# Causal rotary multi-head attention followed by a slot feed-forward block

A Trainium2 kernel in raw Bass, and a series of changes to it. Each change is traced through the code, then its result is given.

The attention block runs one software-pipelined step per head on five engines, with three prologue steps, a `Fori` loop of 16 heads per trip, and a closing range. Projections, scores and value products use float32r operands split into a high and a low part and land in PSUM: `ps_slot` has two halves of two banks each, while `ps_turn` and `ps_y` have two banks each. The scalar engine evacuates and exponentiates, the vector engine takes row maxima and low parts, the Pool engine does part of the rotary work and sums heads, and the sync engine moves rows by DMA. Most hand-overs are semaphores that grow by a fixed amount per head, and most waits compare them with `head.made()`, which is the head number plus one, or with a count built from the head or batch number. The feed-forward block then runs per batch in the same style.

## The inputs

The reference program's inputs, by name, type and shape:

~~~text
L0_attn_x: float32 [8, 1024, 128]
L0_attn_wq: float32 [128, 8, 128]
L0_attn_wk: float32 [128, 8, 128]
L0_attn_wv: float32 [128, 8, 128]
L0_attn_wo: float32 [8, 128, 128]
L0_ffn_gamma_x: float32 [128]
L0_ffn_gamma_slot: float32 [128]
L0_ffn_slot_embeds: float32 [8, 64, 128]
L0_ffn_w1: float32 [128, 512]
L0_ffn_w2: float32 [512, 128]
~~~

## The kernel

This version passes the check below. Parts that the changes do not touch are left out, as marked.

~~~python
from contextlib import ExitStack
import numpy as np
import concourse.bass as bass
from concourse import mybir
P = 128
BANK = 512
ALU = mybir.AluOpType
ACT = mybir.ActivationFunctionType
AX = mybir.AxisListType
F32 = mybir.dt.float32
F32R = mybir.dt.float32r
BF16 = mybir.dt.bfloat16
ROTARY_BASE = 10000.0
MASKED = -1e30
LN_EPS = 1e-5
UNSEEN = 3e38
WQ_HI, WQ_LO, WK_HI, WK_LO = range(4)
class Scope:
    def __init__(self, nc, ctx):
        self.nc, self.ctx = nc, ctx
    def sb(self, name, shape, dt):
        return self.ctx.enter_context(self.nc.sbuf_tensor(name, shape, dt))
    def ps(self, name, shape):
        return self.ctx.enter_context(self.nc.psum_tensor(name, shape, F32))
    def sem(self, name):
        return self.ctx.enter_context(self.nc.semaphore(name))
def matmul_split(pe, out, stat_hi, stat_lo, mov_hi, mov_lo, start, stop):
    pe.matmul(out, stat_hi, mov_hi, start=start, stop=False, skip_group_check=True)
    pe.matmul(out, stat_hi, mov_lo, start=False, stop=False, skip_group_check=True)
    return pe.matmul(out, stat_lo, mov_hi, start=False, stop=stop, skip_group_check=True)
def wait_apart(eng, sem, value, ticks):
    eng.wait_ge(sem, value)
    eng.sem_inc(ticks, 1)
def f32(ap):
    return ap.bitcast(F32)
# ... lines 36 to 42 left out
def prepare_block(nc, x, wq, wk, wv, wo, rope_c, rope_s, kept):
    B, T, M = x.shape
    H = wq.shape[1]
    NT = T // P
# ... lines 47 to 60 left out
        def wvo_made_of(part):
            return kept.wvo[:, part, :, :], ps_w[:, 1, :].rearrange("p (h m) -> p h m", h=H)
# ... lines 63 to 127 left out
TILES = (7, 6, 5, 4, 3, 2, 1, 0)
WIDTH = {t: P * (t + 1) for t in TILES}
PROBS_AT = {t: sum(WIDTH[u] for u in TILES if u > t) for t in TILES}
SLOT_FILLS = {"v": (0, 1), "s32": (1, 1), "k": (2, -1), "q": (3, -1), "s4": (4, 0), "s7": (5, 0),
              "s6": (6, 0), "s5": (7, 0), "s10": (8, 0)}
SLOT_TILES = {"s7": (7,), "s6": (6,), "s5": (5,), "s4": (4,), "s32": (3, 2), "s10": (1, 0)}
NB_SLOT = len(SLOT_FILLS)
TURN_FILLS = {"5b": (0, 1, (5, 4, 6)), "4a": (1, 1, (4, 0, 4)), "7a": (2, 1, (7, 0, 4)), "2": (3, 1, (2, 0, 3)),
              "5a": (4, 1, (5, 0, 4)), "3": (5, 1, (3, 0, 4)), "10": (6, 1, (1, 0, 2), (0, 0, 1)),
              "4b": (7, 0, (4, 4, 5)), "7b": (8, 0, (7, 4, 8)), "6b": (9, 0, (6, 4, 7)), "6a": (10, 0, (6, 0, 4))}
NB_TURN = len(TURN_FILLS)
TURNS_OF_NO_HEAD = 7
X_STEP = 2
class Head:
    def __init__(self, loop, at, heads):
        self.loop, self.at, self.heads = loop, at, heads
        self.par, self.no = at % 2, at % 8
    def step(self, by):
        return Head(self.loop, self.at + by, self.heads)
    def number(self):
        return self.loop * 16 + self.at
    def batch(self):
        return self.loop * 2 + self.at // 8
    def live(self, first=0, end=0):
        return not isinstance(self.loop, int) or first <= self.number() < self.heads + end
    def made(self):
        return self.number() + 1
    def turns(self, name):
        return (self.number() + TURN_FILLS[name][1]) * NB_TURN + (TURN_FILLS[name][0] + 1 - TURNS_OF_NO_HEAD)
def attention_block(nc, x, kept, y_t, inv_rows, B, H, T):
    NT = T // P
    D = P
    heads = B * H
    assert NT == 8 and H == 8 and B % 2 == 0
    with ExitStack() as ctx:
        s = Scope(nc, ctx)
        qk = [[s.sb(f"{n}{i}", [P, 2, T], F32R) for n in "qk"] for i in range(2)]
        v = [s.sb(f"v{i}", [P, 2, NT, 2, D], F32R) for i in range(2)]
        unrot = [s.sb(f"unrot_{n}", [P, T], F32) for n in "qk"]
        rot = [s.sb(f"rot_{n}", [P, T], F32) for n in "qk"]
        swapped = [s.sb(f"swapped_{n}", [P, T], F32) for n in "qk"]
        probs = s.sb("probs", [P, sum(WIDTH.values())], F32)
        pt_low = s.sb("pt_low", [P, 2, 4, BANK], F32R)
        pt_split = s.sb("pt_split", [P, 2, 4, BANK], F32R)
        pt_high = s.sb("pt_high", [P, 2, 4, BANK], F32R)
        inv_b = s.sb("inv_b", [P, T], F32)
        y_head = s.sb("y_head", [P, T], F32)
        y_sum = s.sb("y_sum", [P, T], F32)
        neg_max = s.sb("neg_max", [P, 2, NT], F32)
        sums = s.sb("sums", [P, 2, NT], F32)
        inv = s.sb("inv", [P, 2, NT], F32)
        ident = s.sb("ident1", [P, P], F32)
        causal = s.sb("causal", [P, T], BF16)
        ps_slot = s.ps("ps_slot", [P, 2, T])
        ps_turn = s.ps("ps_turn", [P, 2, BANK])
        ps_y = s.ps("ps_y", [P, 2, BANK])
        consts = s.sem("consts")
        sp_ticks, pool_ticks, dve_ticks = s.sem("sp_ticks"), s.sem("pool_ticks"), s.sem("dve_ticks0")
        x_rows_landed, x_turned, x_hi, x_lo = s.sem("x_rows_landed"), s.sem("x_turned1"), s.sem("x_hi1"), s.sem("x_lo1")
        filled = {name: s.sem(f"filled_{name}") for name in SLOT_FILLS}
        maxed = {t: s.sem(f"maxed{t}") for t in TILES}
        exped = {t: s.sem(f"exped{t}") for t in TILES}
        turned, turn_hi, turn_lo = s.sem("turned"), s.sem("turn_hi"), s.sem("turn_lo")
        raw_made = [s.sem(f"raw_made_{n}") for n in "qk"]
        cos_made = [s.sem(f"cos_made_{n}") for n in "qk"]
        swap_landed = [s.sem(f"swap_landed_{n}") for n in "qk"]
        sin_made = [s.sem(f"sin_made_{n}") for n in "qk"]
        rotated = [s.sem(f"rotated_{n}") for n in "qk"]
        hi_made = [s.sem(f"hi_made_{n}") for n in "qk"]
        lo_made = [s.sem(f"lo_made_{n}") for n in "qk"]
        v_hi, v_lo = s.sem("v_hi"), s.sem("v_lo")
        high_done, split_done, low_done = s.sem("high_done"), s.sem("split_done"), s.sem("low_done")
        inverted, inv_stored, inv_landed = s.sem("inverted"), s.sem("inv_stored"), s.sem("inv_landed")
        y_scaled = [s.sem(f"y_scaled{g}") for g in range(2)]
        y_added, y_stored = s.sem("y_added"), s.sem("y_stored")
        def slot(name, head):
            place, step = SLOT_FILLS[name]
            return ps_slot[:, (head.at + step + place) % 2, :]
        def score_tile(name, head, i):
            t = SLOT_TILES[name][i]
            return slot(name, head)[:, i * BANK:i * BANK + WIDTH[t]]
        def probs_tile(t):
            return probs[:, PROBS_AT[t]:PROBS_AT[t] + WIDTH[t]]
        def turn_bank(name, head):
            return ps_turn[:, (head.at + TURN_FILLS[name][1] + TURN_FILLS[name][0]) % 2, :]
        def turn_views(name, head, part):
            at = 0
            for t, j0, j1 in TURN_FILLS[name][2:]:
                c = (t % 4) * P
                src = turn_bank(name, head)[:, at:at + (j1 - j0) * P].rearrange("p (j c) -> p j c", c=P)
                buf = pt_low if t < 4 else pt_split if j0 == 0 else pt_high
                yield buf[:, part, j0 % 4:j0 % 4 + j1 - j0, c:c + P], src
                at += (j1 - j0) * P
        def v_of(head):
            pair = (head.at + 2) // 2
            tiles = slice(4 * (head.at % 2), 4 * (head.at % 2) + 4)
            return pair % 4 * 2, kept.x_t[pair // 4 % 2], v[pair % 2], tiles
        def steps(eng, step, last):
            for at in range(-2, 1):
                step(Head(0, at, heads))
            with eng.Fori(0, heads // 16 - 1) as loop:
                for at in range(1, 17):
                    step(Head(loop, at, heads))
            for at in range(1, last + 1):
                step(Head(heads // 16 - 1, at, heads))
        def loads_x(head):
            return head.no == X_STEP and head.live() and (not isinstance(head.loop, int) or head.batch() + 1 < B)
        block = ctx.enter_context(nc.Block())
        @block.sync
        def _(sp):
            def load_x_rows(batch):
                sp.dma_start(kept.x_rows[:, :, :], x[batch, :, :].rearrange("(t p) m -> p t m", p=P))\
                  .then_inc(x_rows_landed, 16)
            def swap(which, head):
                if not head.live():
                    return
                wait_apart(sp, raw_made[which], head.made(), sp_ticks)
                if head.step(-1).live():
                    wait_apart(sp, rotated[which], head.step(-1).made(), sp_ticks)
                for half in range(2):
                    sp.dma_start(swapped[which][64 * half:64 * half + 64, :],
                                 unrot[which][64 - 64 * half:128 - 64 * half, :]).then_inc(swap_landed[which], 16)
            def store_inv(head):
                if not head.live():
                    return
                wait_apart(sp, inverted, head.made(), sp_ticks)
                sp.dma_start(inv_rows[head.par, :].rearrange("(p t) -> p t", t=NT), inv[:, head.par, :])\
                  .then_inc(inv_stored, 16)
            def spread_inv(head):
                if not head.live():
                    return
                wait_apart(sp, inv_stored, head.made() * 16, sp_ticks)
                if head.step(-1).live():
                    for g in range(2):
                        wait_apart(sp, y_scaled[g], head.step(-1).made(), sp_ticks)
                sp.dma_start(inv_b[:, :], inv_rows[head.par:head.par + 1, :].to_broadcast([P, T]))\
                  .then_inc(inv_landed, 16)
            def store_y(head):
                if head.no != H - 1 or not head.live():
                    return
                wait_apart(sp, y_added, head.made(), sp_ticks)
                sp.dma_start(y_t[head.batch(), :, :], y_sum[:, :]).then_inc(y_stored, 16)
            def step(head):
                before, after = head.step(-1), head.step(1)
                swap(1, after)
                store_inv(before)
                swap(0, after)
                spread_inv(before)
                store_y(before)
                if loads_x(head.step(2)):
                    load_x_rows(head.step(2).batch() + 1)
            steps(sp, step, 16)
            sp.wait_ge(y_stored, 16 * B)
        @block.gpsimd
        def _(pool):
            pool.memset(ident[:, :], 0.0).then_inc(consts, 1)
            pool.memset(causal[:, :], 0.0).then_inc(consts, 1)
            pool.wait_ge(consts, 2)
            pool.affine_select(out=ident[:, :], in_=ident[:, :], compare_op=ALU.not_equal, fill=1.0,
                               base=0, pattern=[[-1, P]], channel_multiplier=1).then_inc(consts, 1)
            pool.affine_select(out=causal[:, T - P:T], in_=causal[:, T - P:T], compare_op=ALU.is_ge, fill=MASKED,
                               base=0, pattern=[[-1, P]], channel_multiplier=1).then_inc(consts, 1)
            def mul_cos_k(head):
                if not head.live():
                    return
                if head.step(-1).live():
                    wait_apart(pool, lo_made[1], head.step(-1).made(), pool_ticks)
                wait_apart(pool, raw_made[1], head.made(), pool_ticks)
                pool.tensor_tensor(rot[1][:, :], unrot[1][:, :], kept.rope[:, 0, :], ALU.mult).then_inc(cos_made[1], 1)
            def mul_sin(which, head):
                if not head.live():
                    return
                wait_apart(pool, swap_landed[which], head.made() * 32, pool_ticks)
                pool.tensor_tensor(swapped[which][:, :], swapped[which][:, :], kept.rope[:, 1, :],
                                   ALU.mult).then_inc(sin_made[which], 1)
            def split_lo(which, head):
                if not head.live():
                    return
                wait_apart(pool, hi_made[which], head.made(), pool_ticks)
                out = qk[head.par][which]
                pool.tensor_tensor(out[:, 1, :], rot[which][:, :], f32(out[:, 0, :]), ALU.subtract)\
                    .then_inc(lo_made[which], 1)
            def add_y(head):
                if not head.live():
                    return
                if head.no == 0:
                    if head.step(-1).live():
                        wait_apart(pool, y_stored, head.batch() * 16, pool_ticks)
                    for g in range(2):
                        wait_apart(pool, y_scaled[g], head.made(), pool_ticks)
                    pool.tensor_scalar(y_sum[:, :], y_head[:, :], 1.0, 1.0, ALU.mult, ALU.mult).then_inc(y_added, 1)
                else:
                    wait_apart(pool, y_added, head.step(-1).made(), pool_ticks)
                    for g in range(2):
                        wait_apart(pool, y_scaled[g], head.made(), pool_ticks)
                    pool.tensor_tensor(y_sum[:, :], y_sum[:, :], y_head[:, :], ALU.add).then_inc(y_added, 1)
            def step(head):
                before, after = head.step(-1), head.step(1)
                mul_cos_k(after)
                mul_sin(1, after)
                mul_sin(0, after)
                split_lo(1, after)
                split_lo(0, after)
                add_y(before)
            steps(pool, step, 16)
        @block.scalar
        def _(act):
            def exp(name, head, i=0):
# ... lines 336 to 339 left out
                act.activation(probs_tile(t), score_tile(name, head, i), ACT.Exp, scale=-1.0,
                               bias=neg_max[:, head.par, t:t + 1],
                               accum_out=sums[:, head.par, t:t + 1]).then_inc(exped[t], 1)
            def raw(which, head):
                if not head.live():
                    return
                name = "qk"[which]
                act.wait_ge(filled[name], head.made())
                if head.step(-1).live():
                    act.wait_ge(sin_made[which], head.step(-1).made())
                act.activation(unrot[which][:, :], slot(name, head), ACT.Copy).then_inc(raw_made[which], 1)
            def split_hi(which, head):
                if not head.live():
                    return
                act.wait_ge(rotated[which], head.made())
                act.activation(qk[head.par][which][:, 0, :], rot[which][:, :], ACT.Copy).then_inc(hi_made[which], 1)
            def split_v_hi(head):
                if not head.live(-2, -2):
                    return
                _, _, v_pair, tiles = v_of(head)
                act.wait_ge(filled["v"], head.made() + 2)
                act.activation(v_pair[:, 0, tiles, :, :], slot("v", head).rearrange("p (t i d) -> p t i d", t=4, i=2),
                               ACT.Copy).then_inc(v_hi, 1)
            def turn(name, head, weighed=None):
                if not head.live():
                    return
                if weighed is not None and head.step(-1).live():
                    act.wait_ge(weighed, head.step(-1).made())
                act.wait_ge(turned, head.turns(name))
                for hi, src in turn_views(name, head, 0):
                    last = act.activation(hi, src, ACT.Copy)
                last.then_inc(turn_hi, 1)
# ... lines 372 to 379 left out
            def step(head):
                before, after = head.step(-1), head.step(1)
                split_v_hi(before)
                split_hi(0, head)
                exp("s32", before, 1)
                turn("4a", before)
                turn("7a", before)
                exp("s32", before, 0)
                raw(1, after)
                raw(0, after)
                turn("2", before, low_done)
                turn("5a", before)
                exp("s4", head)
                turn("3", before)
                turn("10", before)
                exp("s7", head)
                exp("s6", head)
                turn("4b", head, high_done)
                turn("7b", head)
                split_hi(1, after)
                turn("6b", head)
                exp("s5", head)
                exp("s10", head, 1)
                exp("s10", head, 0)
                turn("6a", head, split_done)
                split_x_hi(head)
                turn("5b", head)
            steps(act, step, 16)
        @block.vector
        def _(dve):
            def rowmax(name, head, i=0):
                if not head.live():
                    return
                t = SLOT_TILES[name][i]
                wait_apart(dve, filled[name], head.made(), dve_ticks)
                tile = score_tile(name, head, i)
                dve.tensor_tensor_reduce(tile, tile, causal[:, T - WIDTH[t]:T], -1.0, UNSEEN, ALU.add, ALU.min,
                                         neg_max[:, head.par, t:t + 1]).then_inc(maxed[t], 1)
            def invert(head):
                if not head.live():
                    return
                for t in TILES:
                    dve.wait_ge(exped[t], head.made())
                dve.reciprocal(inv[:, head.par, :], sums[:, head.par, :]).then_inc(inverted, 1)
            def mul_cos_q(head):
                if not head.live():
                    return
                dve.wait_ge(raw_made[0], head.made())
                if head.step(-1).live():
                    dve.wait_ge(lo_made[0], head.step(-1).made())
                dve.tensor_tensor(rot[0][:, :], slot("q", head), kept.rope[:, 0, :], ALU.mult).then_inc(cos_made[0], 1)
            def rotate_add(which, head):
                if not head.live():
                    return
                dve.wait_ge(cos_made[which], head.made())
                dve.wait_ge(sin_made[which], head.made())
                dve.tensor_tensor(rot[which][:, :], rot[which][:, :], swapped[which][:, :],
                                  ALU.add).then_inc(rotated[which], 1)
            def turn(name, head):
                if not head.live():
                    return
                dve.wait_ge(turn_hi, head.turns(name))
                for (hi, src), (lo, _) in zip(turn_views(name, head, 0), turn_views(name, head, 1)):
                    last = dve.tensor_tensor(lo, src, f32(hi), ALU.subtract)
                last.then_inc(turn_lo, 1)
            def split_v_lo(head):
                if not head.live(-2, -2):
                    return
                _, _, v_pair, tiles = v_of(head)
                dve.wait_ge(v_hi, head.made() + 2)
                dve.tensor_tensor(v_pair[:, 1, tiles, :, :], slot("v", head).rearrange("p (t i d) -> p t i d", t=4, i=2),
                                  f32(v_pair[:, 0, tiles, :, :]), ALU.subtract).then_inc(v_lo, 1)
            def scale_y(g, head):
# ... lines 453 to 456 left out
                if head.step(-1).live():
                    dve.wait_ge(y_added, head.step(-1).made())
                tiles = slice(4 * g, 4 * g + 4)
                dve.tensor_tensor(y_head[:, g * BANK:(g + 1) * BANK].rearrange("d (t p) -> d t p", p=P),
                                  ps_y[:, g, :].rearrange("d (t p) -> d t p", p=P),
                                  inv_b[:, :].rearrange("d (p t) -> d t p", t=NT)[:, tiles, :],
                                  ALU.mult).then_inc(y_scaled[g], 1)
            def split_x_lo(head):
                if not loads_x(head):
# ... lines 466 to 472 left out
            def step(head):
                before, after = head.step(-1), head.step(1)
                mul_cos_q(after)
                invert(before)
                rowmax("s4", head)
                turn("2", before)
                turn("5a", before)
                rowmax("s7", head)
                turn("3", before)
                turn("10", before)
                rowmax("s6", head)
                rotate_add(1, after)
                turn("4b", head)
                rowmax("s5", head)
                turn("7b", head)
                rowmax("s10", head, 0)
                turn("6b", head)
                rowmax("s10", head, 1)
                rotate_add(0, after)
                turn("6a", head)
                split_x_lo(head)
                turn("5b", head)
                scale_y(1, before)
                rowmax("s32", head, 1)
                split_v_lo(head)
                rowmax("s32", head, 0)
                turn("4a", head)
                scale_y(0, before)
                turn("7a", head)
            dve.wait_ge(consts, 4)
            steps(dve, step, 16)
        @block.tensor
        def _(pe):
            def project(which, head):
# ... lines 507 to 512 left out
                for c in range(2):
                    cols = slice(c * BANK, (c + 1) * BANK)
                    last = matmul_split(pe, slot(name, head)[:, cols], w[:, hi, :], w[:, lo, :],
                                        xt[:, 0, cols], xt[:, 1, cols], True, True)
                last.then_inc(filled[name], 1)
            def project_v(head):
                if not head.live(-2, -2):
                    return
                first, xt, _, tiles = v_of(head)
                hi, lo = (kept.wvo[:, part, first:first + 2, :].rearrange("p h d -> p (h d)") for part in range(2))
                for i, t in enumerate(range(tiles.start, tiles.stop)):
                    own = slice(t * P, (t + 1) * P)
                    last = matmul_split(pe, slot("v", head)[:, i * 2 * D:(i + 1) * 2 * D], xt[:, 0, own], xt[:, 1, own],
                                        hi, lo, True, True)
                last.then_inc(filled["v"], 1)
            def scores(name, head):
                if not head.live():
                    return
                q, k = qk[head.par]
                for i, t in enumerate(SLOT_TILES[name]):
                    rows = slice(t * P, (t + 1) * P)
                    for c0 in range(0, WIDTH[t], BANK):
                        cols = slice(c0, min(c0 + BANK, WIDTH[t]))
                        last = matmul_split(pe, score_tile(name, head, i)[:, cols], q[:, 0, rows], q[:, 1, rows],
                                            k[:, 0, cols], k[:, 1, cols], True, True)
                last.then_inc(filled[name], 1)
            def turn(name, head, bank_of=None):
                if not head.live():
                    return
                bank, at = turn_bank(name, head), 0
                for t, j0, j1 in TURN_FILLS[name][2:]:
                    pe.wait_ge(exped[t], head.made())
                if bank_of is not None and bank_of[1].live():
                    pe.wait_ge(turn_lo, bank_of[1].turns(bank_of[0]))
                for t, j0, j1 in TURN_FILLS[name][2:]:
                    for j in range(j0, j1):
                        last = pe.transpose(bank[:, at:at + P], probs_tile(t)[:, j * P:(j + 1) * P], ident[:, :])
                        at += P
                last.then_inc(turned, 1)
# ... lines 552 to 569 left out
            def weigh_high(head):
# ... lines 571 to 573 left out
                if head.step(-1).live():
                    pe.wait_ge(y_scaled[1], head.step(-1).made())
                weigh(head, ps_y[:, 1, :], pt_high, 4, True, False, high_done)
            def weigh_split(head):
                if not head.live():
                    return
                pe.wait_ge(turn_lo, head.turns("5a"))
                weigh(head, ps_y[:, 1, :], pt_split, 0, False, True, split_done)
            def weigh_low(head):
                if not head.live():
                    return
                pe.wait_ge(turn_lo, head.turns("10"))
                if head.step(-1).live():
                    pe.wait_ge(y_scaled[0], head.step(-1).made())
                weigh(head, ps_y[:, 0, :], pt_low, 0, True, True, low_done)
            def free_slot(sem, head, first=0, end=0, ahead=0):
                if head.live(first, end):
                    pe.wait_ge(sem, head.made() + ahead)
            def step(head):
                before, after = head.step(-1), head.step(1)
                if loads_x(before):
                    pe.wait_ge(x_lo, before.batch() * 2 + 2)
                turn("5b", before, ("6b", before))
                free_slot(exped[5], before)
                if head.live() and not before.live():
                    pe.wait_ge(cos_made[0], head.made())
                    pe.wait_ge(raw_made[1], head.made())
                project_v(before)
                free_slot(exped[1], before)
                if before.live():
                    pe.wait_ge(lo_made[0], before.made())
                scores("s32", before)
                turn("4a", before, ("6a", before))
                turn("7a", before, ("5b", before))
                weigh_high(before)
                free_slot(v_lo, before, -2, -2, 2)
                project(1, after)
                free_slot(exped[3], before)
                project(0, after)
                turn("2", before, ("4a", before))
                if head.live():
                    pe.wait_ge(lo_made[1], head.made())
                    pe.wait_ge(lo_made[0], head.made())
                free_slot(raw_made[1], after)
                scores("s4", head)
                turn("5a", before, ("7a", before))
                free_slot(cos_made[0], after)
                scores("s7", head)
                turn("3", before, ("2", before))
                turn("10", before, ("5a", before))
                free_slot(exped[4], head)
                scores("s6", head)
                weigh_split(before)
                turn("4b", head, ("3", before))
                turn("7b", head, ("10", before))
                free_slot(exped[7], head)
                scores("s5", head)
                free_slot(exped[6], head)
                scores("s10", head)
                turn("6b", head, ("4b", head))
                weigh_low(before)
                turn("6a", head, ("7b", head))
                turn_x(head)
            pe.wait_ge(consts, 4)
            steps(pe, step, 16)
ROW_TILES = ((0,), (1,), (2,), (3,), (4, 5), (6, 7), (8, 9), (10, 11))
FFN_FILLS = 12
F_D0, F_D1, F_D2, F_D3, F_TOKENS, F_C0, F_C1, F_C2, F_C3, F_H01, F_H23, F_ZT = range(1, 13)
F_ROWS = (F_D0, F_D1, F_D2, F_D3, F_C0, F_C1, F_C2, F_C3)
def ffn_block(nc, x, y_t, gamma_x, gamma_slot, slots, w1, w2, out):
    B, T, D = x.shape
    N = slots.shape[0] * slots.shape[1]
    F = w1.shape[1]
    NT, NC, FC = T // P, N // P, F // P
    assert D == P and N == BANK and F == BANK and NT == 8 and B % 2 == 0 and B >= 4
    with ExitStack() as ctx:
# ... lines 650 to 718 left out
        def slot(fill):
            return ps_slot[:, (fill - 1) % 2, :]
        def count(b, fill):
            return b * FFN_FILLS + fill
# ... lines 723 to 727 left out
        def half_tiles(half):
            return slice(half * NT // 2, (half + 1) * NT // 2)
        def half_cols(half):
            return slice(half * T // 2, (half + 1) * T // 2)
# ... lines 732 to 737 left out
        def turn_src(bank_no):
            return ps_turn[:, bank_no % 2, :].rearrange("p (j c) -> p j c", c=P)
# ... lines 740 to 742 left out
            def load(b):
                sp.dma_start(y_in[:, :], y_t[b, :, :]).then_inc(in_landed, 16)
                sp.dma_start(x_row[:, :, :], x[b, :, :].rearrange("(t p) m -> p t m", p=P)).then_inc(in_landed, 16)
# ... lines 746 to 777 left out
        def _(pool):
            pool.memset(ident[:, :], 0.0).then_inc(consts, 1)
            pool.memset(minus_half[:, :], -0.5).then_inc(consts, 1)
            pool.memset(out_row[:, :, :], 0.0).then_inc(out_free, 1)
            pool.sem_inc(out_made, 1)
            pool.wait_ge(consts, 2)
            pool.affine_select(out=ident[:, :], in_=ident[:, :], compare_op=ALU.not_equal, fill=1.0,
                               base=0, pattern=[[-1, P]], channel_multiplier=1).then_inc(consts, 1)
            class Steps:
                at = 0
            def step(ins, base):
                Steps.at += 1
                ins.then_inc(ln_step, 1)
                wait_apart(pool, ln_step, base + Steps.at, ticks)
# ... lines 792 to 802 left out
            def second_norm(b, base):
                wait_apart(pool, stats2_b, b + 1, ticks)
                mean_rstd(1, base)
# ... lines 806 to 810 left out
            def norm_rows(b, i):
                wait_apart(pool, inverted, b * 12 + i + 1, ticks)
                _, row = row_tile(i, 0)
                pool.tensor_scalar(row, row, inv[:, i:i + 1], 1.0, ALU.mult, ALU.mult).then_inc(normed, 1)
# ... lines 815 to 826 left out
            def batch(b, par, first, ahead):
                base = 0 if first else (b - 1) * per_batch
                if not first:
                    Steps.at = ahead_of_one
                for i in range(8):
                    norm_rows(b, i)
                if ahead:
                    wait_apart(pool, stats_b, b + 1, ticks)
                    first_norm(base, norm1_known)
                for i in range(8, 12):
                    norm_rows(b, i)
                if not first:
                    second_norm(b - 1, base)
                    output_rows(b - 1)
# ... lines 841 to 854 left out
        def _(act):
            def exp(b, k):
                for i in ROW_TILES[k]:
                    act.wait_ge(maxed, b * 12 + i + 1)
                    src, row = row_tile(i, k)
                    last = act.activation(row, src, ACT.Exp, bias=neg_max[:, i:i + 1], accum_out=sums[:, i:i + 1])
                last.then_inc(exped, 1)
            def copy_turn(b, bank_no):
                act.wait_ge(turned, b * 16 + (bank_no + 2))
                act.activation(turn_dst(bank_no), turn_src(bank_no), ACT.Copy).then_inc(copied[0], 1)
            def split_zt(fill_count, fill):
                act.wait_ge(filled, fill_count)
                act.activation(z_t[:, 0, :], slot(fill), ACT.Copy).then_inc(zt_hi, 1)
            def copy_proc(b):
                act.wait_ge(proc_summed, b + 1)
                act.activation(proc[:, :], ps_acc[:, 1, :], ACT.Copy).then_inc(proc_copied, 1)
            def gelu(b, fill, half):
                act.wait_ge(filled, count(b, fill))
                for i in range(2):
                    act.activation(hid[:, 2 * half + i, :], slot(fill)[:, i * BANK:(i + 1) * BANK],
# ... lines 875 to 880 left out
            def batch(b, first, ahead):
                if not first:
                    copy_proc(b - 1)
                exp(b, 0)
                exp(b, 1)
                copy_turn(b, 0)
                copy_turn(b, 2)
                exp(b, 2)
                exp(b, 3)
                copy_turn(b, 4)
                copy_turn(b, 6)
                exp(b, 4)
                exp(b, 5)
                copy_turn(b, 8)
                act.wait_ge(turned, b * 16 + (9 + 2))
                exp(b, 6)
                copy_turn(b, 10)
                act.wait_ge(turned, b * 16 + (11 + 2))
                exp(b, 7)
                copy_turn(b, 12)
                gelu(b, F_H01, 0)
                gelu(b, F_H23, 1)
                copy_turn(b, 14)
                if ahead:
                    split_zt(count(b, F_ZT), F_ZT)
# ... lines 906 to 911 left out
        def _(dve):
# ... lines 913 to 916 left out
            def add1(fill_count, fill, adds):
                dve.wait_ge(in_landed, adds * 32 - 32)
                dve.wait_ge(filled, fill_count)
                dve.tensor_tensor(res[:, :, :], slot(fill).rearrange("p (t m) -> p t m", m=D), x_row[:, :, :],
                                  ALU.add).then_inc(added1, 1)
# ... lines 922 to 927 left out
            def row_stats(which, adds):
# ... lines 929 to 932 left out
                last.then_inc(tiles_done, 1)
                wait_apart(dve, tiles_done, adds if which else adds - 1, dve_ticks)
                for t in range(NT):
                    last = dve.bn_aggr(mv[:, which, t, :], stats[:, which, t, :])
# ... lines 937 to 947 left out
            def split_zt(splits, fill):
                dve.wait_ge(zt_hi, splits)
                dve.tensor_tensor(z_t[:, 1, :], slot(fill), f32(z_t[:, 0, :]), ALU.subtract).then_inc(zt_lo, 1)
            def rowmax(b, k):
                dve.wait_ge(filled, count(b, F_ROWS[k]))
                for i in ROW_TILES[k]:
                    src, _ = row_tile(i, k)
                    dve.tensor_reduce(neg_max[:, i:i + 1], src, AX.X, ALU.max, negate=True).then_inc(maxed, 1)
            def invert(b, k):
                dve.wait_ge(exped, b * 8 + (k + 1))
                i, n = ROW_TILES[k][0], len(ROW_TILES[k])
                dve.reciprocal(inv[:, i:i + n], sums[:, i:i + n]).then_inc(inverted, n)
            def copy_turn(b, bank_no):
                dve.wait_ge(turned, b * 16 + (bank_no + 2))
                dve.tensor_copy(turn_dst(bank_no), turn_src(bank_no)).then_inc(copied[1], 1)
# ... lines 963 to 969 left out
            for half in range(2):
# ... lines 971 to 978 left out
                last.then_inc(first_stats_a, 1)
                wait_apart(dve, first_stats_a, half + 1, dve_ticks)
                for t in range(tiles.start, tiles.stop):
                    last = dve.bn_aggr(mv[:, 0, t, :], stats[:, 0, t, :])
# ... lines 983 to 1002 left out
            def batch(b, par, first, ahead):
                rowmax(b, 0)
                rowmax(b, 1)
                invert(b, 0)
                x1_rows(par, range(NT // 2))
                invert(b, 1)
                x1_rows(par, range(NT // 2, NT))
                copy_turn(b, 1)
                rowmax(b, 2)
                copy_turn(b, 3)
                invert(b, 2)
                rowmax(b, 3)
                invert(b, 3)
                copy_turn(b, 5)
                if not first:
                    add2(1 - par, b)
                if ahead:
                    add1(count(b, F_TOKENS), F_TOKENS, b + 2)
                copy_turn(b, 7)
                rowmax(b, 4)
                rowmax(b, 5)
                invert(b, 4)
                if ahead:
                    row_stats(0, b + 2)
                invert(b, 5)
                if not first:
                    row_stats(1, b)
                copy_turn(b, 9)
                rowmax(b, 6)
                invert(b, 6)
                split_slot_in(b)
                copy_turn(b, 11)
                rowmax(b, 7)
                if ahead:
                    dve.wait_ge(norm1_known, b + 1)
                    scale_rows(1 - par, half_tiles(0))
                invert(b, 7)
                copy_turn(b, 13)
                if ahead:
                    scale_rows(1 - par, half_tiles(1)).then_inc(z_made, 1)
                copy_turn(b, 15)
                if ahead:
                    split_zt(b + 1, F_ZT)
# ... lines 1046 to 1050 left out
            for half in range(2):
# ... lines 1052 to 1060 left out
                last.then_inc(half_stats_a, 1)
                wait_apart(dve, half_stats_a, half + 1, dve_ticks)
                for t in range(tiles.start, tiles.stop):
                    last = dve.bn_aggr(mv[:, 1, t, :], stats[:, 1, t, :])
# ... lines 1065 to 1071 left out
        def _(pe):
            pe.wait_ge(consts, 3)
            def transposes(dst, src, done, tiles=slice(0, NT)):
                for t in range(tiles.start, tiles.stop):
                    last = pe.transpose(dst(t), src[:, t * P:(t + 1) * P], ident[:, :])
                last.then_inc(done, 1)
            def in_slot(fill):
                return lambda t: slot(fill)[:, t * P:(t + 1) * P]
            def rows(k, by_half=False):
                for i in ROW_TILES[k]:
# ... lines 1082 to 1090 left out
                    else:
                        own = slice((i - 4) * P, (i - 3) * P)
                        last = matmul_split(pe, dst, z_t[:, 0, own], z_t[:, 1, own],
                                            se_t[:, 0, :], se_t[:, 1, :], True, True)
                last.then_inc(filled, 1)
            def turn(b, k):
                for bank_no in (2 * k, 2 * k + 1):
                    i, blocks = (k, bank_no % 2 * 4) if k < 4 else (bank_no - 4, 0)
                    pe.wait_ge(normed, b * 12 + (i + 1))
                    pe.wait_ge(copied[bank_no % 2], b * 8 + (bank_no // 2 + 1))
                    _, row = row_tile(i, k)
                    for j in range(4):
                        last = pe.transpose(ps_turn[:, bank_no % 2, j * P:(j + 1) * P],
                                            row[:, (blocks + j) * P:(blocks + j + 1) * P], ident[:, :])
                    last.then_inc(turned, 1)
# ... lines 1106 to 1120 left out
            def hidden(fill, half):
                for i in range(2):
                    own = slice((2 * half + i) * P, (2 * half + i + 1) * P)
                    last = matmul_split(pe, slot(fill)[:, i * BANK:(i + 1) * BANK], w1_s[:, 0, own], w1_s[:, 1, own],
                                        slot_in[:, 0, :], slot_in[:, 1, :], True, True)
                last.then_inc(filled, 1)
            def z_transposes(par, done, tiles=slice(0, NT)):
                rows_of_z = z_row[par][:, :, :].rearrange("p t m -> p (t m)")
                transposes(in_slot(F_ZT), rows_of_z, done, tiles)
# ... lines 1130 to 1139 left out
            def batch(b, par, first, ahead):
# ... lines 1141 to 1151 left out
                turn(b, 0)
                pe.wait_ge(exped, b * 8 + 1)
                rows(2)
                turn(b, 1)
                pe.wait_ge(exped, b * 8 + 2)
                rows(3)
                if not first:
                    sum_out(b - 1, 1).then_inc(out_summed, 1)
                turn(b, 2)
                pe.wait_ge(exped, b * 8 + 3)
                if ahead:
                    pe.wait_ge(in_landed, b * 32 + 32)
# ... lines 1164 to 1167 left out
                turn(b, 3)
                pe.wait_ge(exped, b * 8 + 4)
                rows(4)
                if ahead:
# ... lines 1172 to 1178 left out
                turn(b, 4)
                pe.wait_ge(exped, b * 8 + 5)
                rows(6)
                sum_slots(par, range(NT // 2, NT)).then_inc(slots_summed, 1)
                turn(b, 5)
                pe.wait_ge(exped, b * 8 + 6)
                rows(7)
                if first:
                    pe.wait_ge(setup, NC + 4)
                pe.wait_ge(slot_in_lo, b + 1)
                pe.wait_ge(exped, b * 8 + 7)
                hidden(F_H01, 0)
                turn(b, 6)
                pe.wait_ge(exped, b * 8 + 8)
                hidden(F_H23, 1)
                turn(b, 7)
# ... lines 1195 to 1212 left out
def build(nc, x, wq, wk, wv, wo, gamma_x, gamma_slot, slots, w1, w2, rope_c, rope_s, out):
    B, T, M = x.shape
    H = wq.shape[1]
    y_t = nc.dram_tensor("y_t", (B, M, T), F32, kind="Internal").ap()
    inv_rows = nc.dram_tensor("inv_rows", (2, T), F32, kind="Internal").ap()
# ... lines 1218 to 1222 left out
_INS = ["L0_attn_x", "L0_attn_wq", "L0_attn_wk", "L0_attn_wv", "L0_attn_wo", "L0_ffn_gamma_x",
        "L0_ffn_gamma_slot", "L0_ffn_slot_embeds", "L0_ffn_w1", "L0_ffn_w2"]
def kernel(**inputs):
# ... lines 1226 to 1231 left out
    args = [nc.dram_tensor(n, a.shape, mybir.dt.from_np(a.dtype), kind="ExternalInput").ap()
            for n, a in arrays.items()]
    out = nc.dram_tensor("out_0", shape, F32, kind="ExternalOutput").ap()
# ... lines 1235 to 1238 left out
~~~

## The check

Each version is built for the chip and then run in the instruction-level simulator with its race detector on. The run must end, and the outputs must be finite and agree with the reference within bounds. A version can fail by a data race (a PSUM bank conflict among them), a semaphore race, a deadlock, NaN or inf, wrong values, a read of memory that it has not written, or a refusal by the build. The simulator fills memory that was never written with NaN and refuses most reads of bytes that still belong to an earlier tile.

## Change 1, to the kernel above

This one passes the check and is taken as given; a later change starts from it.

~~~diff
--- before.py
+++ after.py
@@ -250,16 +250,16 @@
             def store_inv(head):
                 if not head.live():
                     return
-                wait_apart(sp, inverted, head.made(), sp_ticks)
+                sp.wait_ge(inverted, head.made())
                 sp.dma_start(inv_rows[head.par, :].rearrange("(p t) -> p t", t=NT), inv[:, head.par, :])\
                   .then_inc(inv_stored, 16)
             def spread_inv(head):
                 if not head.live():
                     return
-                wait_apart(sp, inv_stored, head.made() * 16, sp_ticks)
+                sp.wait_ge(inv_stored, head.made() * 16)
                 if head.step(-1).live():
                     for g in range(2):
-                        wait_apart(sp, y_scaled[g], head.step(-1).made(), sp_ticks)
+                        sp.wait_ge(y_scaled[g], head.step(-1).made())
                 sp.dma_start(inv_b[:, :], inv_rows[head.par:head.par + 1, :].to_broadcast([P, T]))\
                   .then_inc(inv_landed, 16)
             def store_y(head):
~~~

## Change 2, to the kernel above

~~~diff
--- before.py
+++ after.py
@@ -223,12 +223,12 @@
             tiles = slice(4 * (head.at % 2), 4 * (head.at % 2) + 4)
             return pair % 4 * 2, kept.x_t[pair // 4 % 2], v[pair % 2], tiles
         def steps(eng, step, last):
-            for at in range(-2, 1):
+            for at in range(-2, 2):
                 step(Head(0, at, heads))
             with eng.Fori(0, heads // 16 - 1) as loop:
-                for at in range(1, 17):
+                for at in range(2, 18):
                     step(Head(loop, at, heads))
-            for at in range(1, last + 1):
+            for at in range(2, last + 1):
                 step(Head(heads // 16 - 1, at, heads))
         def loads_x(head):
             return head.no == X_STEP and head.live() and (not isinstance(head.loop, int) or head.batch() + 1 < B)
@@ -599,7 +599,7 @@
                     pe.wait_ge(cos_made[0], head.made())
                     pe.wait_ge(raw_made[1], head.made())
                 project_v(before)
-                free_slot(exped[1], before)
+                free_slot(exped[0], before)
                 if before.live():
                     pe.wait_ge(lo_made[0], before.made())
                 scores("s32", before)
~~~

The change moves one step of `steps` from the loop to the prologue, shifting the later ranges, and makes the tensor engine wait on `exped[0]` instead of `exped[1]` before `scores("s32", before)`. Two things are to be checked: whether each head still runs once with the same buffers and counts, and whether `exped[0]` implies that both `s10` tiles have been read from `ps_slot`.

`heads` is a multiple of 16, since `H == 8` and `B % 2 == 0`. The prologue covers numbers -2 to 1, loop trip i covers 16i+2 to 16i+17, and the closing range covers heads-14 to heads. Each number comes once and in order. At `at` 17, `par` is 1, `no` is 1 and `batch()` is `loop * 2 + 2`, which are the values of number 16·loop+17, so buffers and counts are kept.

`s10` and `s32` of one head use the same half of `ps_slot`: (at+0+8) and (at+1+1) have equal parity. `SLOT_TILES["s10"]` is `(1, 0)`, so tile 1 lies in columns 0:256 and tile 0 in columns 512:640. The scalar engine issues `exp("s10", head, 1)` first, which raises `exped[0]`, and `exp("s10", head, 0)` second, which raises `exped[1]`. Thus `exped[0]` counts the first read and says nothing of the second. The next wait, `lo_made[0]`, was already met before `scores("s4", head)` of that head. The tensor engine can then write tile 3 of `s32` into columns 0:512 while tile 1 is still being read from that bank.

Verdict: it fails with a data race.

Result: the version failed with a data race.

~~~text
PsumBankConflict: PSUM bank conflict (core 0): PE WRITE(ps_slot) and the earlier Activation READ(ps_slot) both use PSUM bank 0, partitions 0-31, and nothing orders them: the earlier instruction is Activation instruction #23 and engine PE is only synchronized with Activation instructions through #22. Two engines may not access one 2048-byte PSUM bank within the same 32-partition quadrant at the same time, reads included and whether or not their bytes overlap (here partitions 0-127 on Activation and 0-127 on PE): the bank is one single-ported RAM per partition and the hardware does not arbitrate. On trn2 the NEFF runs to completion and NRT reports TRAINIUM_NC_ERROR_TYPE_PSUM_COLLISION (NRT_EXEC_COMPLETED_WITH_ERR, code 1004), a colliding read can return corrupted data and a colliding Activation or DVE write is mostly dropped; measured for every pairing of a PE write, an Activation read or write and a DVE read or write in one block, clean across quadrants and across banks. Order the two with a semaphore wait, or put them on different banks. (neuron-cc's scheduler fences such pairs, in a pass concourse does not run; Tile serializes the accesses to each PSUM bank.)
[cut]
~~~

## Change 3, on top of change 1

~~~diff
--- before.py
+++ after.py
@@ -181,8 +181,7 @@
         ps_slot = s.ps("ps_slot", [P, 2, T])
         ps_turn = s.ps("ps_turn", [P, 2, BANK])
         ps_y = s.ps("ps_y", [P, 2, BANK])
-        consts = s.sem("consts")
-        sp_ticks, pool_ticks, dve_ticks = s.sem("sp_ticks"), s.sem("pool_ticks"), s.sem("dve_ticks0")
+        consts, pool_ticks, dve_ticks = s.sem("consts"), s.sem("pool_ticks"), s.sem("dve_ticks0")
         x_rows_landed, x_turned, x_hi, x_lo = s.sem("x_rows_landed"), s.sem("x_turned1"), s.sem("x_hi1"), s.sem("x_lo1")
         filled = {name: s.sem(f"filled_{name}") for name in SLOT_FILLS}
         maxed = {t: s.sem(f"maxed{t}") for t in TILES}
@@ -223,12 +222,12 @@
             tiles = slice(4 * (head.at % 2), 4 * (head.at % 2) + 4)
             return pair % 4 * 2, kept.x_t[pair // 4 % 2], v[pair % 2], tiles
         def steps(eng, step, last):
-            for at in range(-2, 1):
+            for at in range(-2, 2):
                 step(Head(0, at, heads))
             with eng.Fori(0, heads // 16 - 1) as loop:
-                for at in range(1, 17):
+                for at in range(2, 18):
                     step(Head(loop, at, heads))
-            for at in range(1, last + 1):
+            for at in range(2, last + 1):
                 step(Head(heads // 16 - 1, at, heads))
         def loads_x(head):
             return head.no == X_STEP and head.live() and (not isinstance(head.loop, int) or head.batch() + 1 < B)
@@ -241,9 +240,9 @@
             def swap(which, head):
                 if not head.live():
                     return
-                wait_apart(sp, raw_made[which], head.made(), sp_ticks)
+                sp.wait_ge(raw_made[which], head.made())
                 if head.step(-1).live():
-                    wait_apart(sp, rotated[which], head.step(-1).made(), sp_ticks)
+                    sp.wait_ge(rotated[which], head.step(-1).made())
                 for half in range(2):
                     sp.dma_start(swapped[which][64 * half:64 * half + 64, :],
                                  unrot[which][64 - 64 * half:128 - 64 * half, :]).then_inc(swap_landed[which], 16)
@@ -265,7 +264,7 @@
             def store_y(head):
                 if head.no != H - 1 or not head.live():
                     return
-                wait_apart(sp, y_added, head.made(), sp_ticks)
+                sp.wait_ge(y_added, head.made())
                 sp.dma_start(y_t[head.batch(), :, :], y_sum[:, :]).then_inc(y_stored, 16)
             def step(head):
                 before, after = head.step(-1), head.step(1)
@@ -617,6 +616,7 @@
                 free_slot(raw_made[1], after)
                 scores("s4", head)
                 turn("5a", before, ("7a", before))
+                free_slot(raw_made[0], after)
                 free_slot(cos_made[0], after)
                 scores("s7", head)
                 turn("3", before, ("2", before))
~~~

The change removes `sp_ticks`, makes the remaining sync-engine waits plain, moves one step of `steps` into the prologue, and adds a tensor-engine wait on `raw_made[0]` before `scores("s7", head)`. Two things are to be checked: whether every DMA in `swap` and `store_y` stays behind all its waits, and whether the shifted ranges in `steps` keep each head's buffers and semaphore counts.

For head n, `swap` waits for n+1 on `raw_made[which]`, raised by the activation that fills `unrot[which]`, and for n on `rotated[which]`, raised by `rotate_add` after head n-1's read of `swapped[which]`. Both waits precede both DMAs on the sync queue, whose sequencer waits before dispatch. `store_y` acts at `head.no == H - 1` and waits for n+1 = 8(b+1); `add_y` raises `y_added` once per head, so all eight heads of batch b are in `y_sum`. `store_inv` and `spread_inv` are plain in the version it starts from, so the sync block no longer names `sp_ticks`.

`steps` covers -2 to 1, then 16i+2 to 16i+17, then heads-14 to heads, each number once. At `at` 17, `par` 1, `no` 1 and `batch()` `loop * 2 + 2` match number 16·loop+17; `slot` and `turn_bank` use parity, `v_of` repeats every 16 values of `at`, and `made()` and `turns` use `number()`.

The added wait closes no circle: `mul_cos_q` itself waits for `raw_made[0]` before raising `cos_made[0]`, which the next line awaited already.

Verdict: it passes the check.

Result: the version passed the check.

## Change 4, to the kernel above

~~~diff
--- before.py
+++ after.py
@@ -223,12 +223,12 @@
             tiles = slice(4 * (head.at % 2), 4 * (head.at % 2) + 4)
             return pair % 4 * 2, kept.x_t[pair // 4 % 2], v[pair % 2], tiles
         def steps(eng, step, last):
-            for at in range(-2, 1):
+            for at in range(-2, 2):
                 step(Head(0, at, heads))
             with eng.Fori(0, heads // 16 - 1) as loop:
-                for at in range(1, 17):
+                for at in range(2, 18):
                     step(Head(loop, at, heads))
-            for at in range(1, last + 1):
+            for at in range(2, last + 1):
                 step(Head(heads // 16 - 1, at, heads))
         def loads_x(head):
             return head.no == X_STEP and head.live() and (not isinstance(head.loop, int) or head.batch() + 1 < B)
~~~

The change has `steps` run one more step before the `Fori` loop and shifts the loop and the start of the closing range up by one. Two things are to be checked: whether every engine still runs each head exactly once and in order, and whether `par`, `batch()`, `v_of` and `loads_x` give the same buffers and loads when `at` reaches 17 and beyond.

`H == 8` and `B % 2 == 0` make `heads` a multiple of 16. The prologue runs numbers -2 to 1, trip i of the loop runs 16i+2 to 16i+17 with i up to heads/16 - 2, and the closing range runs heads-14 to heads, since every engine passes `last` as 16. The last trip ends at heads-15, so the union is -2 to heads, once each and ascending. Inside the loop `live()` is always true, and the neighbours used, `at` 0 to 19, have real head numbers there.

At `at` 17, `par` is 1, `no` is 1 and `batch()` is `loop * 2 + 2`, which are the values of number 16·loop+17. `v_of` gives pair 9 there and pair 1 at `at` 1; both yield first head 2, `kept.x_t[0]`, `v[1]` and tiles 4:8. The sync engine asks `loads_x(head.step(2))`, true at `at` 0, in the prologue, and at `at` 8 and 16, inside the loop, under either numbering. The moved step asks about `at` 3 and loads nothing. The largest batch loaded in the loop is B-1.

Verdict: it passes the check.

Result: the version passed the check.

## Change 5, to the kernel above

~~~diff
--- before.py
+++ after.py
@@ -424,7 +424,7 @@
             def mul_cos_q(head):
                 if not head.live():
                     return
-                dve.wait_ge(raw_made[0], head.made())
+                dve.wait_ge(filled["q"], head.made())
                 if head.step(-1).live():
                     dve.wait_ge(lo_made[0], head.step(-1).made())
                 dve.tensor_tensor(rot[0][:, :], slot("q", head), kept.rope[:, 0, :], ALU.mult).then_inc(cos_made[0], 1)
@@ -617,6 +617,7 @@
                 free_slot(raw_made[1], after)
                 scores("s4", head)
                 turn("5a", before, ("7a", before))
+                free_slot(raw_made[0], after)
                 free_slot(cos_made[0], after)
                 scores("s7", head)
                 turn("3", before, ("2", before))
~~~

The change makes `mul_cos_q` wait on `filled["q"]` instead of `raw_made[0]`, and adds a tensor-engine wait on `raw_made[0]` before `scores("s7", head)`. Two things are to be checked: whether `raw` and `mul_cos_q` may read the same `ps_slot` banks without an order between them, and whether `scores("s7", head)` overwrites that slot only after both reads have finished.

`raw` for q waits for `filled["q"]` and, past head 0, for the previous head's `sin_made[0]`; then the scalar engine reads `slot("q", head)`. `mul_cos_q` now waits for `filled["q"]` and, past head 0, for the previous head's `lo_made[0]`; then the vector engine reads the same slot. For head 0 both reduce to `filled["q"]` reaching 1, so one increment releases both engines. Each read spans 1024 fp32 columns, two whole banks, on all 128 partitions. The Trainium skill, "PSUM — Partial Sum Buffer", states that two engines on one bank and quadrant collide, reads against reads included, and that the hardware does not arbitrate. No wait in either function names the other's `raw_made[0]` or `cos_made[0]`, so the two reads may coincide.

`scores("s7", head)` uses half (at+0+5) % 2, and q of `after` uses (at+1-1+3) % 2, the same half. The tensor engine waits there for both `raw_made[0]` and `cos_made[0]` of `after`, so the overwrite follows both reads. That place holds, but the unordered pair of reads remains a race.

Verdict: it fails with a data race.

Result: the version failed with a data race.

~~~text
PsumBankConflict: PSUM bank conflict (core 0): Activation READ(ps_slot) and the earlier DVE READ(ps_slot) both use PSUM bank 0, partitions 0-31, and nothing orders them: the earlier instruction is DVE instruction #8 and engine Activation is only synchronized with DVE instructions through #7. Two engines may not access one 2048-byte PSUM bank within the same 32-partition quadrant at the same time, reads included and whether or not their bytes overlap (here partitions 0-127 on DVE and 0-127 on Activation): the bank is one single-ported RAM per partition and the hardware does not arbitrate. On trn2 the NEFF runs to completion and NRT reports TRAINIUM_NC_ERROR_TYPE_PSUM_COLLISION (NRT_EXEC_COMPLETED_WITH_ERR, code 1004), a colliding read can return corrupted data and a colliding Activation or DVE write is mostly dropped; measured for every pairing of a PE write, an Activation read or write and a DVE read or write in one block, clean across quadrants and across banks. Order the two with a semaphore wait, or put them on different banks. (neuron-cc's scheduler fences such pairs, in a pass concourse does not run; Tile serializes the accesses to each PSUM bank.)
[cut]
~~~
